# A change to a kernel

A Trainium2 kernel in Tile for eight cores. Each change is traced through the code before it is run; then its result is given, and at the end why.

## The inputs

From the reference program:

~~~python
kernel_name = 'mk_macaron_d2_jaxref_r4_8c5c6d'
~~~

The reference program's inputs, by name, type and shape, before any split over the cores:

~~~text
L0_attn_x: bfloat16 [8, 512, 256]
L0_attn_wq: bfloat16 [256, 256]
L0_attn_wk: bfloat16 [256, 256]
L0_attn_wv: bfloat16 [256, 256]
L0_attn_in_proj_w: bfloat16 [768, 256]
L0_attn_in_proj_b: bfloat16 [768]
L0_attn_out_w: bfloat16 [256, 256]
L0_attn_out_b: bfloat16 [256]
L0_ffn_Wg: bfloat16 [256, 8]
L0_ffn_W1: bfloat16 [8, 256, 1024]
L0_ffn_b1: bfloat16 [8, 1024]
L0_ffn_W2: bfloat16 [8, 1024, 256]
L0_ffn_b2: bfloat16 [8, 256]
L1_attn_w_q: bfloat16 [16, 256, 64]
L1_attn_w_k: bfloat16 [16, 256, 64]
L1_attn_w_v: bfloat16 [16, 256, 64]
L1_attn_w_o: bfloat16 [1024, 256]
L1_ffn_gate_w: bfloat16 [16, 256]
L1_ffn_w1: bfloat16 [16, 256, 128]
L1_ffn_w2: bfloat16 [16, 128, 256]
L1_ffn_w3: bfloat16 [16, 256, 128]
L1_ffn_ws1: bfloat16 [256, 256]
L1_ffn_ws2: bfloat16 [256, 256]
L1_ffn_ws3: bfloat16 [256, 256]
~~~

## The kernel

This version passes the check below. Parts that the changes do not touch are left out, as marked.

~~~python
import numpy as np
from concourse import mybir
import concourse.bass as bass
F32 = mybir.dt.float32
F16 = mybir.dt.float16
BF = mybir.dt.bfloat16
ALU = mybir.AluOpType
ACTF = mybir.ActivationFunctionType
AX = mybir.AxisListType
PE = mybir.EngineType.PE
def input_shard_spec():
    return {"L0_attn_x": (("core_a", "core_b", "hbm"), None, None)}
def _tables():
    i = np.arange(128, dtype=np.float32)
    theta = (np.float32(10000.0) ** (np.float32(-2.0) * (i - np.float32(1.0)) / np.float32(256))).astype(np.float32)
    ang = (theta[:, None] * np.arange(512, dtype=np.float32)[None, :]).astype(np.float32)
    cos = np.cos(ang.astype(np.float64)).astype(np.float32)
    sin = np.sin(ang.astype(np.float64)).astype(np.float32)
    r, c = np.arange(64), np.arange(128)
    big = np.float32(-60000.0)
    pA, mA = np.zeros((128, 2, 128), np.float32), np.zeros((128, 2, 128), np.float32)
    for t in range(2):
# ... lines 23 to 29 left out
class K:
    def __init__(self, tc, ins, outs):
        self.tc, self.nc, self.ins, self.out = tc, tc.nc, ins, outs[0]
    def load_first(self):
        nc, cp, ins = self.nc, self.cp, self.ins
        x_in = ins["L0_attn_x"]
        xbf = self.hq.tile([128, 4, 256], BF, name="xbf", tag="h4")
        for i in range(4):
            nc.sync.dma_start(out=xbf[:, i, :], in_=x_in[0, i * 128:(i + 1) * 128, :])
        nc.scalar.preload_act_table(ACTF.Gelu)
        cos, sin, eye, pA, pB, mA, mB = _tables()
        c = np.arange(128)
        self.t = {}
        for n, arr in (("eye", eye), ("cos", cos), ("sin", sin), ("pA", pA), ("pB", pB), ("mA", mA), ("mB", mB),
                       ("hm", (c[:, None] // 32 % 2 == np.arange(2)[None, :])), ("blk", (c[:, None] // 16 == c[None, :] // 16)), ("sel8", (c[:, None] == 16 * np.arange(8)[None, :]))):
            self.t[n] = nc.inline_tensor(np.ascontiguousarray(arr.astype(np.float32)), name="t_" + n)
        self.idh = cp.tile([128, 128], F16, name="idh")
        self.idb = cp.tile([128, 128], BF, name="idb")
        self.id8 = cp.tile([8, 8], F32, name="id8")
        self.blk = cp.tile([128, 128], BF, name="blk")
        self.sel8 = cp.tile([128, 8], F32, name="sel8")
        nc.gpsimd.dma_start(out=self.idh[:], in_=self.t["eye"][:])
        nc.gpsimd.dma_start(out=self.idb[:], in_=self.t["eye"][:])
        self.wg = cp.tile([128, 2, 8], BF, name="wg")
        nc.scalar.dma_start(out=self.wg[:], in_=ins["L0_ffn_Wg"].rearrange("(k p) e -> p k e", p=128))
        b1n = self.hq.tile([64, 128], BF, name="b1n", tag="h5")
        nc.scalar.dma_start(out=b1n[:], in_=ins["L0_ffn_b1"].rearrange("e (m f) -> (e m) f", f=128))
        nc.scalar.dma_start(out=self.id8[:], in_=self.t["eye"][0:8, 0:8])
        nc.gpsimd.dma_start(out=self.blk[:], in_=self.t["blk"][:])
        nc.scalar.dma_start(out=self.sel8[:], in_=self.t["sel8"][:])
        self.mhalf = cp.tile([128, 4], F32, name="mhalf")
        nc.vector.memset(self.mhalf[:], -0.5)
        self.ones_b = cp.tile([128, 128], BF, name="ones_b")
        nc.vector.memset(self.ones_b[:], 1.0)
        self.ones_f = cp.tile([128, 128], F32, name="ones_f")
        nc.vector.memset(self.ones_f[:], 1.0)
        self.w1 = [self.hq.tile([128, 2, 2, 1024], BF, name="w1", tag="a%d" % j) for j in range(4)]
        self.w2 = self.bw.tile([128, 8, 8, 256], BF, name="w2", tag="w2")
        self.b2 = cp.tile([8, 256], BF, name="b2")
        for e in range(4):
            nc.sync.dma_start(out=self.w1[e // 2][:, e % 2], in_=ins["L0_ffn_W1"][e].rearrange("(k p) f -> p k f", p=128))
        self.x = cp.tile([128, 4, 256], F32, name="x")
        for i in range(4):
            nc.vector.tensor_copy(self.x[:, i, :], xbf[:, i, :])
        self.b1T = cp.tile([128, 64], F32, name="b1T")
        ps = self.pt.tile([128, 1024], BF, name="psb1", tag="T")
        nc.tensor.transpose(ps[:, 0:64], b1n[:], self.idb[0:64, 0:64])
        nc.vector.tensor_copy(self.b1T[:], ps[:, 0:64])
    def load_dma2(self, after):
        nc, cp, ins = self.nc, self.cp, self.ins
        for e in range(4, 8):
            d = nc.sync.dma_start(out=self.w1[e // 2][:, e % 2], in_=ins["L0_ffn_W1"][e].rearrange("(k p) f -> p k f", p=128))
            if e == 4:
                self.tc.add_manual_dep(d.ins, after.ins.name, mybir.DependencyInfo(mybir.DependencyClass.Sync, mybir.DependencyReason.DATA),
                                       reason="loads start behind the score exchange")
        nc.sync.dma_start(out=self.b2[:], in_=ins["L0_ffn_b2"][:, :])
        self.cos = cp.tile([128, 512], F32, name="cos")
        self.sin = cp.tile([128, 2, 512], F32, name="sin")
        self.pA = cp.tile([128, 2, 128], BF, name="pA")
        self.pB = cp.tile([128, 64], BF, name="pB")
        self.mA = cp.tile([128, 2, 128], BF, name="mA")
        self.mB = cp.tile([128, 64], BF, name="mB")
        nc.sync.dma_start(out=self.cos[:], in_=self.t["cos"][:])
        nc.sync.dma_start(out=self.sin[:], in_=self.t["sin"].rearrange("p (s c) -> p s c", s=2))
        nc.gpsimd.dma_start(out=self.pA[:], in_=self.t["pA"].rearrange("p (s c) -> p s c", s=2))
        nc.gpsimd.dma_start(out=self.pB[:], in_=self.t["pB"][:])
        nc.gpsimd.dma_start(out=self.mA[:], in_=self.t["mA"].rearrange("p (s c) -> p s c", s=2))
        nc.gpsimd.dma_start(out=self.mB[:], in_=self.t["mB"][:])
        self.va = cp.tile([128, 4, 16, 32], F16, name="va")
        nc.gpsimd.memset(self.va[:], 1.0)
        self.hm = cp.tile([128, 2], F32, name="hm")
        nc.gpsimd.dma_start(out=self.hm[:], in_=self.t["hm"][:])
        self.wn = wn = {}
        for n in ("wq", "wk", "wv"):
            wn[n] = self.sp.tile([128, 2, 256], BF, name="n" + n)
            nc.sync.dma_start(out=wn[n][:], in_=ins["L0_attn_" + n].rearrange("(p two) i -> p two i", two=2))
        self.ipn = self.sp.tile([128, 6, 256], BF, name="ipn")
        nc.sync.dma_start(out=self.ipn[:], in_=ins["L0_attn_in_proj_w"].rearrange("(m p) i -> p m i", p=128))
        self.own = self.sp.tile([128, 2, 256], BF, name="own")
        nc.sync.dma_start(out=self.own[:], in_=ins["L0_attn_out_w"].rearrange("(m p) i -> p m i", p=128))
        self.bn = self.sp.tile([1, 2, 256], BF, name="bn")
        nc.sync.dma_start(out=self.bn.rearrange("p a d -> p (a d)")[:], in_=ins["L0_attn_in_proj_b"][0:512].unsqueeze(0))
        self.vb = cp.tile([1, 256], BF, name="vb")
        nc.sync.dma_start(out=self.vb[:], in_=ins["L0_attn_in_proj_b"][512:768].unsqueeze(0))
        self.ob = cp.tile([1, 256], BF, name="ob")
        nc.sync.dma_start(out=self.ob[:], in_=ins["L0_attn_out_b"][:].unsqueeze(0))
        for e in range(8):
            nc.sync.dma_start(out=self.w2[:, e], in_=ins["L0_ffn_W2"][e].rearrange("(m p) d -> p m d", p=128))
        self.gwn = self.sp.tile([16, 256], BF, name="gwn")
        nc.sync.dma_start(out=self.gwn[:], in_=ins["L1_ffn_gate_w"][:, :])
    def reload_w1(self):
        nc, ins = self.nc, self.ins
        self.w1 = [self.bw.tile([128, 2, 2, 1024], BF, name="w1", tag="h%d" % j) for j in range(4)]
        for e in range(8):
            nc.sync.dma_start(out=self.w1[e // 2][:, e % 2], in_=ins["L0_ffn_W1"][e].rearrange("(k p) f -> p k f", p=128))
    def load_ffn1(self):
        nc, ins = self.nc, self.ins
        F = [self.bw.tile([128, 4096], BF, name="fw", tag="h%d" % j) for j in range(4)]
# ... lines 128 to 131 left out
        for t, n in ((self.s1, "ws1"), (self.s3, "ws3"), (self.s2, "ws2")):
            nc.sync.dma_start(out=t, in_=ins["L1_ffn_" + n].rearrange("(k p) f -> p k f", p=128))
        for e4 in range(4):
            sl = slice(4 * e4, 4 * e4 + 4)
            for t, n in ((self.f1, "w1"), (self.f3, "w3")):
                for dk in range(2):
                    nc.sync.dma_start(out=t[:, sl, dk, :], in_=ins["L1_ffn_" + n][sl, dk * 128:(dk + 1) * 128, :].rearrange("e p f -> p e f"))
            nc.sync.dma_start(out=self.f2[:, sl], in_=ins["L1_ffn_w2"][sl].rearrange("e p d -> p e d"))
    def load_attn1(self):
        nc, ins = self.nc, self.ins
        A = self.bw.tile([128, 16384], BF, name="aww", tag="w2")
        self.aw = {}
        for i, n in enumerate(("q", "k", "v")):
            t = A[:, 2048 * i:2048 * (i + 1)].rearrange("p (k h c) -> p k h c", k=2, c=64)
            for dk in range(2):
                nc.sync.dma_start(out=t[:, dk], in_=ins["L1_attn_w_" + n][:, dk * 128:(dk + 1) * 128, :].rearrange("h p c -> p h c"))
            self.aw[n] = t
        self.awo = A[:, 6144:8192].rearrange("p (k d) -> p k d", d=256)
        nc.sync.dma_start(out=self.awo, in_=ins["L1_attn_w_o"].rearrange("(k p) d -> p k d", p=128))
    def prep_attn0(self):
        nc, cp = self.nc, self.cp
        self.wT = {}
        owp = self.sp.tile([128, 2, 16, 32], BF, name="owp")
        nc.vector.memset(owp[:], 0.0)
        nc.gpsimd.tensor_copy(owp[:, :, :, 0:16], self.own.rearrange("p m (h d) -> p m h d", d=16)[:])
        for n in ("wq", "wk", "wv"):
            ps = self.pt.tile([128, 2, 2, 128], BF, name="psw", tag="T")
# ... lines 159 to 161 left out
            t = cp.tile([128, 2, 2, 128], BF, name="T" + n)
# ... lines 163 to 165 left out
        for qi, n in enumerate(("q", "k")):
            t = cp.tile([128, 2, 16, 32], BF, name="ip" + n)
            nc.vector.memset(t[:], 0.0)
            ps = self.pt.tile([128, 2, 2, 128], BF, name="psw", tag="T")
# ... lines 170 to 176 left out
        t = cp.tile([128, 2, 256], BF, name="ipv")
        ps = self.pt.tile([128, 2, 2, 128], BF, name="psw", tag="T")
# ... lines 179 to 184 left out
        t = cp.tile([128, 4, 256], BF, name="owT")
        ps = self.pt.tile([128, 4, 2, 128], BF, name="psw2", tag="T")
# ... lines 187 to 192 left out
        self.brow = cp.tile([1, 2, 16, 32], BF, name="brow")
# ... lines 194 to 199 left out
        self.gwT = cp.tile([128, 2, 16], BF, name="gwT")
        ps = self.pt.tile([128, 2, 16], BF, name="psg", tag="T")
# ... lines 202 to 204 left out
    def ln_hl(self, lo=True, keep=False, sp=None, xhT=None):
        nc, sp = self.nc, sp or self.sp
        xn = sp.tile([128, 4, 256], F32, name="xn", tag="xn") if lo or keep else None
        xh = sp.tile([128, 4, 256], F16, name="xh", tag="xh")
        if xhT is None:
            xhT = sp.tile([128, 2, 512], F16, name="xhT", tag="xhT")
        st = sp.tile([128, 4, 6], F32, name="st", tag="st")
        mv = sp.tile([128, 4, 2], F32, name="mv", tag="mv")
        ve = sp.tile([128, 4], F32, name="ve", tag="ve")
        rs = sp.tile([128, 4], F32, name="rs", tag="rs")
        nb = sp.tile([128, 4], F32, name="nb", tag="nb")
        if lo:
            xl = sp.tile([128, 4, 256], F16, name="xl", tag="xl")
            xlT = sp.tile([128, 2, 512], F16, name="xlT", tag="xlT")
        for i in range(4):
            h = slice(i, i + 1)
            nc.vector.bn_stats(out=st[:, i, :], in_=self.x[:, i, :])
            nc.vector.bn_aggr(out=mv[:, i, :], in_=st[:, i, :])
            nc.vector.tensor_scalar(out=ve[:, h], in0=mv[:, i, 1:2], scalar1=1e-5, scalar2=None, op0=ALU.add)
            nc.gpsimd.tensor_tensor(out=rs[:, h], in0=ve[:, h], in1=self.mhalf[:, h], op=ALU.pow)
        for i in range(4):
# ... lines 226 to 232 left out
            ps = self.pt.tile([128, 2, 128], F16, name="psxh", tag="T")
            for dk in range(2):
                nc.tensor.transpose(ps[:, dk, :], xh[:, i, dk * 128:(dk + 1) * 128], self.idh[:])
            (nc.scalar.copy if i % 2 == 0 and lo else nc.vector.tensor_copy)(xhT[:, :, i * 128:(i + 1) * 128], ps[:])
            if lo:
                nc.vector.scalar_tensor_tensor(out=nb[:, h], in0=mv[:, i, 0:1], scalar=-1.0, in1=rs[:, h], op0=ALU.mult, op1=ALU.mult)
                nc.scalar.activation(xn[:, i, :], self.x[:, i, :], ACTF.Identity, scale=rs[:, h], bias=nb[:, h])
        if lo:
            for i in range(4):
                nc.vector.tensor_tensor(out=xl[:, i, :], in0=xn[:, i, :], in1=xh[:, i, :], op=ALU.subtract)
                ps = self.pt.tile([128, 2, 128], F16, name="psxl", tag="T")
                for dk in range(2):
# ... lines 245 to 247 left out
        if keep:
            r1 = sp.tile([128, 4], F32, name="r1", tag="r1")
            nc.vector.tensor_scalar(out=r1[:], in0=rs[:], scalar1=1.0, scalar2=None, op0=ALU.add)
            for i in range(4):
                nc.scalar.activation(xn[:, i, :], self.x[:, i, :], ACTF.Identity, scale=r1[:, i:i + 1], bias=nb[:, i:i + 1])
        return xn, xhT
    def ln_fast(self, keep=False):
        nc, sp, tc = self.nc, self.sp, self.tc
        E = mybir.EngineType
        xs = sp.tile([128, 4, 256], F32, name="xn", tag="xn") if keep else None
        xh = sp.tile([128, 4, 256], F16, name="xh", tag="xh")
        xhT = sp.tile([128, 2, 512], F16, name="xhT", tag="xhT")
        st = sp.tile([128, 4, 6], F32, name="st", tag="st")
        mv = sp.tile([128, 4, 2], F32, name="mv", tag="mv")
        ve, rs, nb, r1 = (sp.tile([128, 4], F32, name=n, tag=n) for n in ("ve", "rs", "nb", "r1"))
        def head(i):
            h = slice(i, i + 1)
            nc.vector.bn_stats(out=st[:, i, :], in_=self.x[:, i, :])
            nc.vector.bn_aggr(out=mv[:, i, :], in_=st[:, i, :])
            nc.vector.tensor_scalar(out=ve[:, h], in0=mv[:, i, 1:2], scalar1=1e-5, scalar2=None, op0=ALU.add)
            nc.gpsimd.tensor_tensor(out=rs[:, h], in0=ve[:, h], in1=self.mhalf[:, h], op=ALU.pow)
        def mid(i):
            h = slice(i, i + 1)
            nc.vector.scalar_tensor_tensor(out=nb[:, h], in0=mv[:, i, 0:1], scalar=-1.0, in1=rs[:, h], op0=ALU.mult, op1=ALU.mult)
            nc.scalar.activation(xh[:, i, :], self.x[:, i, :], ACTF.Identity, scale=rs[:, h], bias=nb[:, h])
        def tail(i):
            ps = self.pt.tile([128, 2, 128], F16, name="psxh", tag="T")
            for dk in range(2):
                nc.tensor.transpose(ps[:, dk, :], xh[:, i, dk * 128:(dk + 1) * 128], self.idh[:])
            nc.vector.tensor_copy(xhT[:, :, i * 128:(i + 1) * 128], ps[:])
        with tc.manual_schedule(engines={PE, E.DVE, E.Pool, E.Activation}):
            for f, i in ((head, 0), (head, 1), (head, 2), (mid, 0), (head, 3), (mid, 1), (mid, 2), (tail, 0), (mid, 3), (tail, 1), (tail, 2), (tail, 3)):
                f(i)
            if keep:
                nc.vector.tensor_scalar(out=r1[:], in0=rs[:], scalar1=1.0, scalar2=None, op0=ALU.add)
                for i in range(4):
                    nc.scalar.activation(xs[:, i, :], self.x[:, i, :], ACTF.Identity, scale=r1[:, i:i + 1], bias=nb[:, i:i + 1])
        return xs, xhT
    def topk(self, xhT, xlT, res):
        nc, sp, tc = self.nc, self.sp, self.tc
        pk = self.pk
        zl = pk.tile([8, 512], F32, name="zl", tag="K")
# ... lines 290 to 294 left out
        ST = sp.tile([8, 512], F32, name="ST", tag="ST")
        nc.scalar.activation(ST[:], zl[:], ACTF.Tanh, scale=0.5)
        nc.vector.tensor_scalar(out=ST[:], in0=ST[:], scalar1=0.5, scalar2=0.5, op0=ALU.mult, op1=ALU.add)
        Sm = sp.tile([128, 32], F32, name="Sm", tag="Sm")
        nc.scalar.dma_start(out=Sm[:], in_=ST.rearrange("e (c j) -> e c j", j=32)[:])
# ... lines 300 to 305 left out
        Sp = pk.tile([128, 4, 8], F32, name="Sp", tag="K")
        for i in range(4):
            nc.tensor.transpose(Sp[:, i, :], ST[:, i * 128:(i + 1) * 128], self.id8[:])
        S = sp.tile([128, 4, 8], F32, name="S", tag="S")
        nc.vector.tensor_copy(S[:], Sp[:])
        thr = sp.tile([128, 1], F32, name="thr", tag="thr")
# ... lines 312 to 314 left out
        NIT = 24
        for it in range(NIT):
            cmp = sp.tile([128, 256], BF, name="cmp", tag="cmp")
            cn = sp.tile([128, 1], BF, name="cn", tag="cn")
            with nc.allow_low_precision(reason="counts up to 256 are exact"):
                ci = nc.vector.tensor_scalar(out=cmp[:], in0=evf[:], scalar1=thr[:, 0:1], scalar2=None, op0=ALU.is_ge, op1=ALU.add, accum_out=cn[:])
            if it == 0:
                self.cmp0 = ci
            tot = pk.tile([128, 1], F32, name="tot", tag="K")
            nc.tensor.matmul(tot[:], lhsT=self.blk[:], rhs=cn[:], start=True, stop=True)
            u = sp.tile([128, 1], F32, name="u", tag="u")
            last = it == NIT - 1
            s = 2.0 ** -(it + 2) if not last else 2.0 ** -(it + 1)
            nc.vector.tensor_scalar(out=u[:], in0=tot[:], scalar1=1023.5, scalar2=2.0 * s if not last else s, op0=ALU.is_ge, op1=ALU.mult)
            nc.vector.scalar_tensor_tensor(out=thr[:], in0=u[:], scalar=-s, in1=thr[:], op0=ALU.add, op1=ALU.add)
            yield
        t8 = sp.tile([128, 8], F32, name="t8", tag="t8")
        nc.vector.tensor_scalar(out=t8[:], in0=self.sel8[:], scalar1=thr[:, 0:1], scalar2=None, op0=ALU.mult)
        tb = pk.tile([128, 8], F32, name="tb", tag="K")
        nc.tensor.matmul(tb[:], lhsT=self.ones_f[:], rhs=t8[:], start=True, stop=True)
        tbs = sp.tile([128, 8], F32, name="tbs", tag="tbs")
        nc.vector.tensor_copy(tbs[:], tb[:])
        coef = sp.tile([128, 4, 8], F32, name="coef", tag="coef")
        nc.vector.tensor_tensor(out=coef[:], in0=S[:], in1=tbs.unsqueeze(1).to_broadcast([128, 4, 8]), op=ALU.is_ge)
        nc.vector.scalar_tensor_tensor(out=coef[:], in0=coef[:], scalar=0.5, in1=S[:], op0=ALU.mult, op1=ALU.mult)
        coefh = sp.tile([128, 4, 8], F16, name="coefh", tag="coefh")
        nc.vector.tensor_copy(coefh[:], coef[:])
        yield
        ctp = pk.tile([8, 4, 128], F16, name="ctp", tag="K")
        for i in range(4):
            nc.tensor.transpose(ctp[:, i, :], coefh[:, i, :], self.idh[:])
        cT = sp.tile([8, 4, 128], F16, name="cT", tag="cT")
        nc.vector.tensor_copy(cT[:], ctp[:])
        res["coef"], res["cT"] = coef, cT
        yield
    def ffn0(self, first):
        nc, sp, tc = self.nc, self.sp, self.tc
        with tc.psum_pool(name="pt", bufs=2, reuse_waits="tile") as self.pt, tc.psum_pool(name="pk", bufs=1, reuse_waits="tile") as self.pk, \
                tc.psum_pool(name="ph", bufs=3, reuse_waits="tile") as ph, tc.psum_pool(name="po", bufs=2, reuse_waits="tile") as po:
            if first:
                self.load_first()
            else:
                tc.keep_in_program_order(nc.scalar.preload_act_table(ACTF.Gelu))
            xhT, xlT = self.ln_hl()
            res = {}
            tk = self.topk(xhT, xlT, res)
            hs = []
            blk = 0
            prep = self.prep_attn0() if first else None
            psn = lambda shape, dt, name: ph.tile(shape, dt, name=name, tag="H")
            pipes = []
            ml = [[(g, i) for g in range(4)] for i in range(2)]
            def w2tile(i):
                psb = self.pk.tile([128, 256], F32, name="psb", tag="K")
                nc.tensor.matmul(psb[:], lhsT=res["cT"][:, i, :], rhs=self.b2[:], start=True, stop=True)
                for e in range(8):
                    ps = (po.tile([128, 256], F32, name="pso", tag="O") if e % 2 or first else ph.tile([128, 256], F32, name="pso", tag="H"))
                    for m in range(8):
                        nc.tensor.matmul(ps[:], lhsT=hs[e][:, m, i * 128:(i + 1) * 128], rhs=self.w2[:, e, m, :], start=m == 0, stop=m == 7)
                    if e == 0:
                        nc.vector.tensor_tensor(out=self.x[:, i, :], in0=psb[:], in1=self.x[:, i, :], op=ALU.add)
                    nc.vector.scalar_tensor_tensor(out=self.x[:, i, :], in0=ps[:], scalar=res["coef"][:, i, e:e + 1], in1=self.x[:, i, :],
                                                   op0=ALU.mult, op1=ALU.add)
                    if first and i == 0:
                        next(prep, None)
                    elif first and e > 1:
                        if e < 7 or i == 3:
                            next(pipes[-1], None)
                    elif len(pipes) > 1:
                        next(pipes[-2], None)
                    if first and (i == 2 and e > 3 or i == 3 and e > 2):
                        q = ml[i - 2]
                        if q:
                            self.mpair(*q.pop(0), [psn([128, 2, 256], F32, "psm") for _ in range(2)])
                if first:
                    g = self.pipe(i, psn if i < 3 else None)
                    next(g)
                    if i == 3:
                        next(pipes[-1], None)
                    pipes.append(g)
            E = mybir.EngineType
            with tc.manual_schedule(engines={PE, E.SP, E.DVE, E.Pool} if first else {PE}):
                for e in range(8):
                    h = (self.bw if first and e < 4 else self.hq).tile([128, 8, 512], BF, name="h%d" % e, tag=("h%d" if first or e > 3 else "a%d") % e)
                    for m in range(8):
                        ps = ph.tile([128, 512], F32, name="psh", tag="H")
                        for dk in range(2):
                            nc.tensor.matmul(ps[:], lhsT=self.w1[e // 2][:, e % 2, dk, m * 128:(m + 1) * 128], rhs=xhT[:, dk, :], start=dk == 0, stop=dk == 1)
                        nc.scalar.activation(h[:, m, :], ps[:], ACTF.Gelu, bias=self.b1T[:, e * 8 + m:e * 8 + m + 1])
                        blk += 1
                        if blk in (2, 8) or (blk >= 13 and blk % 2):
                            next(tk, None)
                        if first and blk == 16:
                            self.load_dma2(self.cmp0)
                    hs.append(h)
                for _ in tk:
                    pass
                if not first:
                    self.load_ffn1()
                w2tile(0)
            with tc.manual_schedule(engines={PE}):
                if first:
                    for _ in prep:
                        pass
                    tc.keep_in_program_order(nc.scalar.preload_act_table_set("natural_log_exp_and_others"))
                    self.setup_attn0()
                for i in range(1, 4):
                    w2tile(i)
            if first:
                self.pipe3 = pipes[-1]
    def setup_attn0(self):
        ap, hq = self.ap, self.hq
        self.qh, self.ql, self.kk = (hq.tile([128, 2, 4, 512], F16, name=n, tag="a%d" % j) for j, n in enumerate(("qh", "ql", "kk")))
        om = hq.tile([128, 2, 2048], F16, name="om", tag="a3")
        self.oT = om[:, 0].rearrange("p (g t) -> p g t", g=4)
        self.Ms = om[:, 1].rearrange("p (g i c) -> p g i c", g=4, i=4)
        self.nc.gpsimd.memset(om[:, 1], 0.0)
    def pipe(self, i, psn):
        nc, sp, ap = self.nc, self.sp, self.ap
        t = slice(i * 128, (i + 1) * 128)
        T = lambda shape, dt, n: ap.tile(shape, dt, name=n, tag=n)
        st, mv, ve, rs, nb = (T([128, w], F32, "L" + n) for n, w in (("st", 6), ("mv", 2), ("ve", 1), ("rs", 1), ("nb", 1)))
        tt = sp.tile([128, 4, 2, 128], F32, name="tt", tag="xn")
        tv = sp.tile([128, 2, 2, 128], F32, name="tv", tag="xh")
        tx = sp.tile([128, 2, 2, 128], F32, name="tx", tag="xl")
        xn, xh, xl = tx[:, 0].rearrange("p a b -> p (a b)"), T([128, 256], F16, "Lxh"), T([128, 256], F16, "Lxl")
        nc.vector.bn_stats(out=st[:], in_=self.x[:, i, :])
        nc.vector.bn_aggr(out=mv[:], in_=st[:])
        nc.vector.tensor_scalar(out=ve[:], in0=mv[:, 1:2], scalar1=1e-5, scalar2=None, op0=ALU.add)
        nc.gpsimd.tensor_tensor(out=rs[:], in0=ve[:], in1=self.mhalf[:, 0:1], op=ALU.pow)
        nc.vector.tensor_scalar(out=xh[:], in0=self.x[:, i, :], scalar1=mv[:, 0:1], scalar2=rs[:], op0=ALU.subtract, op1=ALU.mult)
        nc.vector.scalar_tensor_tensor(out=nb[:], in0=mv[:, 0:1], scalar=-1.0, in1=rs[:], op0=ALU.mult, op1=ALU.mult)
        nc.scalar.activation(xn, self.x[:, i, :], ACTF.Identity, scale=rs[:], bias=nb[:])
        nc.vector.tensor_tensor(out=xl[:], in0=xn, in1=xh[:], op=ALU.subtract)
        yield
        psn = psn or self.psn3
        xT = T([128, 2, 2, 128], F16, "LxT")
        for a, src in enumerate((xh, xl)):
            ps = psn([128, 2, 128], F16, "psxT")
            for dk in range(2):
# ... lines 455 to 458 left out
        for n in ("wq", "wk", "wv"):
            ps = psn([128, 2, 128], F32, "psr")
            terms = [(a, dk) for a in range(2 if n != "wv" else 1) for dk in range(2)]
            for eo in range(2):
                for c, (a, dk) in enumerate(terms):
                    nc.tensor.matmul(ps[:, eo, :], lhsT=self.wT[n][:, dk, eo, :], rhs=xT[:, a, dk, :], start=c == 0, stop=c == len(terms) - 1)
            t1, t2 = {"wq": (tt[:, 0], tt[:, 1]), "wk": (tt[:, 2], tt[:, 3]), "wv": (tv[:, 0], tv[:, 1])}[n]
            cosb = self.cos[:, t].unsqueeze(1).to_broadcast([128, 2, 128])
            if n == "wv":
# ... lines 468 to 472 left out
                yv = T([128, 2, 128], F16, "yv")
                nc.gpsimd.tensor_tensor(out=yv[:], in0=t1, in1=t2, op=ALU.add)
                y[n] = (yv,)
            else:
                yf, yh, yl = T([128, 2, 128], F32, "yf" + n), T([128, 2, 128], BF, "yh" + n), T([128, 2, 128], BF, "yl" + n)
                nc.vector.tensor_tensor(out=t1, in0=ps[:], in1=cosb, op=ALU.mult)
                for eo in range(2):
                    nc.vector.tensor_tensor(out=t2[:, eo, :], in0=ps[:, 1 - eo, :], in1=self.sin[:, eo, t], op=ALU.mult)
                (nc.vector if i == 3 else nc.gpsimd).tensor_tensor(out=yf[:], in0=t1, in1=t2, op=ALU.add)
                nc.scalar.copy(yh[:], yf[:])
                (nc.vector if i == 3 else nc.gpsimd).tensor_tensor(out=yl[:], in0=yf[:], in1=yh[:], op=ALU.subtract)
                y[n] = (yh, yl)
            yield
        for a, (n, src) in enumerate((("q", "wq"), ("k", "wk"))):
            w = self.wT["ip" + n].rearrange("p e h d -> p e (h d)")
            ps = psn([128, 4, 128], F32, "psq")
# ... lines 489 to 500 left out
            else:
                th, tl = T([128, 4, 128], F16, "th"), T([128, 4, 128], F16, "tl")
                nc.scalar.copy(th[:], ps[:])
                for x in range(2):
                    if i == 3 and x == 1:
                        nc.vector.tensor_scalar(out=self.qh[:, x, :, t], in0=th[:], scalar1=self.hm[:, x:x + 1], scalar2=None, op0=ALU.mult)
                    else:
# ... lines 508 to 513 left out
        ps = psn([128, 256], F32, "psv")
# ... lines 515 to 519 left out
    def mpair(self, g, i, ps):
        nc = self.nc
        N = (i + 1) * 128
        rr = [slice(64 * a, 64 * a + 64) for a in range(2)]
        for x in range(2):
            for a, r in enumerate(rr):
                nc.tensor.matmul(ps[a][:, x, 0:N], lhsT=self.qh[r, x, g, i * 128:(i + 1) * 128], rhs=self.kk[r, 0, g, 0:N], start=x == 0, stop=False, skip_group_check=True)
        for t in range(2):
            c0 = i * 128 + 64 * t
            for x in range(2):
                for a, r in enumerate(rr):
                    nc.tensor.matmul(ps[a][:, x, c0:c0 + 64], lhsT=self.mA[r, t, :], rhs=self.mB[r, :], start=False, stop=True, skip_group_check=True)
        for a in range(2):
            c0 = 64 * a + 16
            nc.vector.tensor_reduce(out=self.Ms[:, g, i, c0:c0 + 33:32], in_=ps[a][:, :, 0:N], axis=AX.X, op=ALU.max, negate=True)
    def mtile(self, g, i, x, ps):
        nc = self.nc
        N = (i + 1) * 128
        for a in range(2):
            r = slice(64 * a, 64 * a + 64)
            nc.tensor.matmul(ps[:, a, 0:N], lhsT=self.qh[r, x, g, i * 128:(i + 1) * 128], rhs=self.kk[r, 0, g, 0:N], start=True, stop=True)
        for t in range(2):
            for a in range(2):
                r = slice(64 * a, 64 * a + 64)
                c0 = i * 128 + 64 * t
                nc.tensor.matmul(ps[:, a, c0:c0 + 64], lhsT=self.mA[r, t, :], rhs=self.mB[r, :], start=False, stop=True, skip_group_check=True)
        c0 = 32 * x + 16
        nc.vector.tensor_reduce(out=self.Ms[:, g, i, c0:c0 + 65:64], in_=ps[:, :, 0:N], axis=AX.X, op=ALU.max, negate=True)
    def attn0(self):
        nc, sp, ap, tc = self.nc, self.sp, self.ap, self.tc
# ... lines 550 to 553 left out
        with tc.psum_pool(name="pa", bufs=3, reuse_waits="tile") as pa, tc.psum_pool(name="pb2", bufs=2, reuse_waits="tile") as pb:
            nps = [0]
            def psn3(shape, dt, name):
                nps[0] += 1
                return pb.tile(shape, dt, name=name, tag="po")
            self.psn3 = psn3
            def mtile(g, i, x):
                self.mtile(g, i, x, pa.tile([128, 2, 512], F32, name="psm", tag="A"))
                if i == 3 and x == 1:
                    pend_end.append([g, 2])
            def maxend(g):
                mt = pa.tile([128, 2, 1024], F16, name="mt", tag="A")
                for i in range(4):
                    nc.tensor.transpose(mt[:, 0, i * 128:(i + 1) * 128], Ms[:, g, i, :], self.idh[:])
                for x in range(2):
                    nc.vector.scalar_tensor_tensor(out=ql[x][:, g, :], in0=mt[:, 0, 0:512], scalar=self.hm[:, x:x + 1], in1=ql[x][:, g, :], op0=ALU.mult, op1=ALU.add)
            acc = {}
            def pv(g, kt, Ps):
                q0 = kt * 128
                if kt == 0:
                    acc[g] = pb.tile([128, 512], F32, name="po", tag="po")
                po = acc[g]
                for j in range(4):
                    nc.tensor.matmul(po[32 * j:32 * j + 32, q0:512], lhsT=va[:, kt, g * 4 + j, :], rhs=Ps[j % 2][:, j // 2, q0:512],
                                     start=kt == 0, stop=kt == 3, tile_position=(0, 32 * j), skip_group_check=True)
                if g == 3:
                    sl = slice(q0, q0 + 128)
                    UL = ap.tile([128, 2, 128], F32, name="U", tag=("th", "tl")[kt % 2])
                    U, L = UL[:, 0], UL[:, 1]
                    nc.vector.tensor_copy(U, po[:, sl])
                    nc.vector.stream_shuffle(L, U, [16] * 32)
                    nc.scalar.activation(L, L, ACTF.Ln)
                    nc.scalar.activation(L, L, ACTF.Exp, scale=-1.0)
                    nc.vector.tensor_tensor(out=oT[:, g, sl], in0=U, in1=L, op=ALU.mult)
                elif kt == 3:
                    L = ap.tile([128, 512], F32, name="L", tag="R")
                    nc.vector.stream_shuffle(L[:], po[:], [16] * 32)
                    nc.scalar.activation(L[:], L[:], ACTF.Ln)
                    nc.scalar.activation(L[:], L[:], ACTF.Exp, scale=-1.0)
                    nc.vector.tensor_tensor(out=oT[:, g, :], in0=po[:], in1=L[:], op=ALU.mult)
            def outp(i):
                ps = pa.tile([128, 256], F32, name="psx", tag="A")
                for g in range(4):
                    nc.tensor.matmul(ps[:], lhsT=oT[:, g, i * 128:(i + 1) * 128], rhs=self.wT["ow"][:, g, :], start=g == 0, stop=False)
                nc.tensor.matmul(ps[:], lhsT=self.ones_b[0:1, :], rhs=self.ob[:], start=False, stop=True)
                nc.vector.tensor_tensor(out=self.x[:, i, :], in0=ps[:], in1=self.x[:, i, :], op=ALU.add)
            def ptile(g, kt, jj):
                q0 = kt * 128
                ps = pa.tile([128, 2, 512], F32, name="pss", tag="A")
                for n, (kt_, qt_) in enumerate(((kh, qh[jj]), (kl, qh[jj]), (kh, ql[jj]))):
                    for a in range(2):
                        r = slice(64 * a, 64 * a + 64)
# ... lines 606 to 612 left out
                P = self.hq.tile([128, 2, 512], BF, name="P", tag="h%d" % (4 + nP[0] % 4))
# ... lines 614 to 616 left out
            pend_end = []
            early = [(g, 2, jj) for g in range(2) for jj in range(2)]
            mlist = [(0, 3, 0), (0, 3, 1)] + [(g, i, jj) for g in range(1, 4) for i in (2, 3) for jj in range(2) if (g, i) != (1, 2)]
            nP = [0]
            plist = [(g, kt, jj) for g in range(4) for kt in range(4) for jj in range(2)]
            def nextm():
                if mlist:
                    mtile(*mlist.pop(0))
                for e in pend_end:
                    e[1] -= 1
                if pend_end and (pend_end[0][1] <= 0):
                    maxend(pend_end.pop(0)[0])
            with tc.manual_schedule(engines={PE}):
                for k, m in enumerate(early):
                    mtile(*m)
                    if k >= 2:
                        next(self.pipe3, None)
                for _ in self.pipe3:
                    pass
                for n in range(2):
                    nextm()
                maxend(pend_end.pop(0)[0])
                prev, cur = None, []
                for n, (g, kt, jj) in enumerate(plist):
                    cur.append(ptile(g, kt, jj))
                    nextm()
                    if jj == 1:
                        if prev is not None:
                            pv(*prev)
                            if g == 3 and kt > 1:
                                outp(kt - 2)
                        prev, cur = (g, kt, cur), []
# ... lines 649 to 651 left out
    def ffn1(self, last=False, xT=None):
        nc, sp, fp, tc = self.nc, self.sp, self.fp, self.tc
        with tc.psum_pool(name="pt", bufs=1 if last else 2, reuse_waits="tile") as self.pt, tc.psum_pool(name="pf", bufs=2, reuse_waits="tile") as pf, \
                tc.psum_pool(name="py", bufs=1, reuse_waits="tile") as py:
            self.ffn1_body(pf, py, last, xT)
    def ffn1_last(self, pf, py, xT, cbc, order, gate_exp):
        nc, fp, tc = self.nc, self.fp, self.tc
        for pi, (i0, i1) in enumerate(((0, 3), (3, 4))):
            T = (i1 - i0) * 128
            t = slice(128 * i0, 128 * i1)
            yp = py.tile([128, 2 - pi, 512], F32, name="yp", tag="Y%d" % pi)
            pend = []
            def second(n, a2, w2):
                for i in range(i1 - i0):
                    nc.tensor.matmul(yp[:, i // 2, (i % 2) * 256:(i % 2) * 256 + 256], lhsT=a2[:, i * 128:(i + 1) * 128], rhs=w2,
                                     start=n == 0 and i % 2 == 0, stop=n == len(order) - 1, skip_group_check=True)
            for n, (kind, e) in enumerate(order):
                p1 = pf.tile([128, T], F32, name="p1", tag="P1")
                p3 = pf.tile([128, T], F32, name="p3", tag="P3")
# ... lines 671 to 674 left out
                sg = fp.tile([128, T], BF, name="sgh", tag="sg")
                with tc.issue_after(gate_exp.ins):
                    nc.scalar.activation(sg[:], p1[:], ACTF.Silu)
                a = fp.tile([128, T], BF, name="ah", tag="a")
                nc.vector.tensor_tensor(out=a[:], in0=p3[:], in1=sg[:], op=ALU.mult)
                if kind == "e":
                    a2 = fp.tile([128, T], BF, name="a2h", tag="a2")
                    (nc.gpsimd if e % 4 and e < 14 else nc.vector).tensor_tensor(out=a2[:], in0=a[:], in1=cbc[:, e, t], op=ALU.mult)
                    pend.append((n, a2, self.f2[:, e, :]))
                else:
# ... lines 685 to 689 left out
            xo = self.op.tile([128, 2 * T], BF, name="xo%d" % pi)
            nc.vector.scalar_tensor_tensor(out=xo[:], in0=yp.rearrange("p a b -> p (a b)")[:, 0:2 * T], scalar=0.5,
                                           in1=self.x.rearrange("p i d -> p (i d)")[:, 256 * i0:256 * i1], op0=ALU.mult, op1=ALU.add)
            every = self.op.tile([128, 8, 2 * T], BF, name="every%d" % pi)
            with tc.collective(replica_groups=[list(range(8))], shared_outs=[every[:]], sems=1) as cc:
# ... lines 695 to 697 left out
            for r in range(8):
                (nc.scalar if r % 2 and pi else nc.sync).dma_start(out=self.out[r, t].rearrange("(i p) d -> p i d", p=128),
                                                                   in_=every[:, r, :].rearrange("p (i d) -> p i d", d=256))
    def ffn1_body(self, pf, py, last, xT):
        nc, sp, fp, tc = self.nc, self.sp, self.fp, self.tc
# ... lines 703 to 705 left out
        zl = self.pt.tile([128, 4, 16], F32, name="zl1", tag="T")
# ... lines 707 to 709 left out
        T = lambda n, sh=[128, 4, 16], dt=F32: sp.tile(sh, dt, name=n, tag=n)
# ... lines 711 to 715 left out
        sm = T("g_sm", [128, 4])
        nc.vector.tensor_reduce(out=sm[:], in_=ze[:], axis=AX.X, op=ALU.add)
        nc.vector.reciprocal(sm[:], sm[:])
        sc = T("g_sc")
# ... lines 720 to 725 left out
        gc = T("g_gc", [128, 16])
        nc.vector.tensor_reduce(out=gc[:], in_=gr.rearrange("p i a b -> p (i a) b")[:], axis=AX.X, op=ALU.add)
        nc.vector.tensor_scalar(out=gc[:], in0=gc[:], scalar1=1.5, scalar2=None, op0=ALU.is_lt)
        ms = T("g_ms")
# ... lines 730 to 738 left out
        ctp = self.pt.tile([16, 4, 128], BF, name="ctp1", tag="T")
# ... lines 740 to 743 left out
        cd = self.dp.tile([16, 512], BF, name="cd", tag="cd")
        nc.sync.dma_start(out=cd[:], in_=cT[:])
        cbc = self.cbp.tile([128, 16, 512], BF, name="cbc", tag="cbc")
        for e in range(16):
            nc.sync.dma_start(out=cbc[:, e, :], in_=cd[e:e + 1, :].to_broadcast([128, 512]))
        order = [("s", 0), ("s", 1)] + [("e", e) for e in range(16)]
        def second(n, a2, w2, tiles=range(4)):
            for i in tiles:
                nc.tensor.matmul(ypa[:, i // 2, (i % 2) * 256:(i % 2) * 256 + 256], lhsT=a2[:, i * 128:(i + 1) * 128], rhs=w2,
                                 start=n == 0 and i % 2 == 0, stop=n == len(order) - 1, skip_group_check=True)
        if last:
            self.ffn1_last(pf, py, xT, cbc, order, gate_exp)
            return
        ypa = py.tile([128, 2, 512], F32, name="ypa", tag="Y")
        pend = []
        for n, (kind, e) in enumerate(order):
            p1 = pf.tile([128, 512], F32, name="p1", tag="P1")
            p3 = pf.tile([128, 512], F32, name="p3", tag="P3")
# ... lines 762 to 767 left out
            sg = fp.tile([128, 512], BF, name="sg", tag="sg")
            with tc.issue_after(gate_exp.ins):
                nc.scalar.activation(sg[:], p1[:], ACTF.Silu)
            a = fp.tile([128, 512], BF, name="a", tag="a")
            nc.vector.tensor_tensor(out=a[:], in0=p3[:], in1=sg[:], op=ALU.mult)
            if kind == "e":
                a2 = fp.tile([128, 512], BF, name="a2", tag="a2")
                (nc.gpsimd if e % 4 and e < 14 else nc.vector).tensor_tensor(out=a2[:], in0=a[:], in1=cbc[:, e, :], op=ALU.mult)
                pend.append((n, a2, self.f2[:, e, :]))
            else:
# ... lines 778 to 780 left out
        with tc.manual_schedule(engines={PE}):
            for p in pend[:-2]:
                second(*p)
            for i in (0, 2, 1, 3):
                for p in pend[-2:]:
                    second(*p, tiles=(i,))
                nc.vector.scalar_tensor_tensor(out=self.x[:, i, :], in0=ypa[:, i // 2, (i % 2) * 256:(i % 2) * 256 + 256], scalar=0.5,
                                               in1=self.x[:, i, :], op0=ALU.mult, op1=ALU.add)
    def attn1(self):
        nc, sp, ap, tc = self.nc, self.sp, self.ap, self.tc
        aw = {n: self.aw[n].rearrange("p k h c -> p k (h c)") for n in ("q", "k", "v")}
        qk = {n: ap.tile([128, 8, 512], BF, name="a1" + n) for n in ("q", "k")}
        v = ap.tile([128, 4, 1040], BF, name="a1v")
        v4 = v.rearrange("p i (h c) -> p i h c", c=65)
        nc.gpsimd.memset(v4[:, :, :, 64:65], 1.0)
        zn = ap.tile([128, 4, 1024], BF, name="zn")
        lall = ap.tile([128, 16, 4], F32, name="lall")
        zT = ap.tile([128, 8, 512], BF, name="zT")
        cnt = ap.tile([128, 2], F32, name="cnt")
        flag = ap.tile([1, 1], mybir.dt.int32, name="flag")
# ... lines 801 to 803 left out
        with tc.psum_pool(name="pa", bufs=2, reuse_waits="tile") as pa, tc.psum_pool(name="pl", bufs=2, reuse_waits="tile") as pb, \
                tc.psum_pool(name="pz", bufs=2, reuse_waits="tile") as pz:
            pos, Ps = {}, {}
            def proj(n, m):
                ps = pz.tile([128, 512], F32, name="psq1", tag="po")
                for dk in range(2):
                    nc.tensor.matmul(ps[:], lhsT=aw[n][:, dk, m * 128:(m + 1) * 128], rhs=xT[:, dk, :], start=dk == 0, stop=dk == 1)
                (nc.scalar.copy if m == 0 and n == "k" else nc.vector.tensor_copy)(qk[n][:, m, :], ps[:])
            def vproj(c, i):
                ps = pz.tile([128, 512], F32, name="psv1", tag="po")
                for dk in range(2):
                    nc.tensor.matmul(ps[:], lhsT=xT[:, dk, i * 128:(i + 1) * 128], rhs=aw["v"][:, dk, c * 512:(c + 1) * 512], start=dk == 0, stop=dk == 1)
                nc.vector.tensor_copy(v4[:, i, c * 8:(c + 1) * 8, 0:64], ps.rearrange("p (h c) -> p h c", c=64)[:])
            def score(n):
                hp, kt = n // 4, n % 4
                ps = pa.tile([128, 2, 512], F32, name="pss1", tag="A")
                for j in range(2):
                    r = slice(64 * j, 64 * j + 64)
                    nc.tensor.matmul(ps[:, j, :], lhsT=qk["k"][r, hp, kt * 128:(kt + 1) * 128], rhs=qk["q"][r, hp, :], start=True, stop=True)
                Ps[n] = self.Pp.tile([128, 2, 512], BF, name="P", tag="P")
                nc.scalar.activation(Ps[n][:], ps[:], ACTF.Exp, scale=0.125)
            def pv(n):
                hp, kt = n // 4, n % 4
                P = Ps.pop(n)
                for j in range(2):
                    h = hp * 2 + j
                    if kt == 0:
                        pos[h] = pb.tile([128, 4, 65], F32, name="po1", tag="Z")
# ... lines 832 to 835 left out
                    if kt == 3:
                        R = ap.tile([128, 4], F32, name="R", tag="R%d" % j)
# ... lines 838 to 840 left out
            def turn(hp):
                ps = pz.tile([128, 4, 128], BF, name="pszt", tag="po")
                for i in range(4):
                    nc.tensor.transpose(ps[:, i, :], zn[:, i, hp * 128:(hp + 1) * 128], self.idb[:])
                nc.vector.tensor_copy(zT[:, hp, :], ps.rearrange("p i c -> p (i c)")[:])
            def zmm(i, m):
                nc.tensor.matmul(psz[i // 2][:, i % 2, :], lhsT=zT[:, m, i * 128:(i + 1) * 128], rhs=self.awo[:, m, :], start=m == 0 and i % 2 == 0, stop=m == 7,
                                 skip_group_check=True)
# ... lines 849 to 851 left out
            with tc.manual_schedule(engines={PE}):
# ... lines 853 to 858 left out
                for n in range(32):
                    if n < 30:
                        score(n + 2)
                    if n == 31:
                        psz[1] = pa.tile([128, 2, 256], F32, name="psz1", tag="A")
# ... lines 864 to 872 left out
                    if n == 25:
                        psz[0] = pz.tile([128, 2, 256], F32, name="psz0", tag="po")
# ... lines 875 to 887 left out
            g = ap.tile([128, 64], BF, name="g")
# ... lines 889 to 892 left out
            pc = pz.tile([1, 2], F32, name="pc", tag="po")
            nc.tensor.matmul(pc[:], lhsT=self.ones_f[:, 0:1], rhs=cnt[:], start=True, stop=True)
            cs = ap.tile([1, 1], F32, name="cs")
# ... lines 896 to 910 left out
    def outproj(self, pz, zT, xs):
        nc = self.nc
        for i in range(4):
            ps = pz.tile([128, 256], F32, name="psz", tag="Z")
            for m in range(8):
                nc.tensor.matmul(ps[:], lhsT=zT[:, m, i * 128:(i + 1) * 128], rhs=self.awo[:, m, :], start=m == 0, stop=m == 7)
            nc.vector.tensor_tensor(out=self.x[:, i, :], in0=ps[:], in1=xs[:, i, :], op=ALU.add)
    def attn1_max(self, qk, v, zT):
        nc, tc = self.nc, self.tc
        q, k, z = (t.rearrange("p m t -> p (m t)") for t in (qk["q"], qk["k"], zT))
        with tc.psum_pool(name="fs", bufs=2) as fs, tc.psum_pool(name="ft", bufs=2) as ft, tc.psum_pool(name="fo", bufs=2) as fo, tc.sbuf_pool(name="fb", bufs=2) as fb:
            with tc.For_i(0, 8, 1) as hp:
                for j in range(2):
                    r = slice(64 * j, 64 * j + 64)
                    qb = fb.tile([64, 512], BF, name="fq", tag="q")
                    kb = fb.tile([64, 512], BF, name="fk", tag="k")
                    vb = fb.tile([128, 4, 64], BF, name="fv", tag="v")
                    zb = fb.tile([64, 512], BF, name="fz", tag="z")
# ... lines 929 to 931 left out
                    for i in range(4):
                        ps = fs.tile([128, 512], F32, name="fps", tag="S")
                        nc.tensor.matmul(ps[:], lhsT=qb[:, i * 128:(i + 1) * 128], rhs=kb[:], start=True, stop=True)
                        m = fb.tile([128, 1], F32, name="fm", tag="m")
                        nc.vector.tensor_reduce(out=m[:], in_=ps[:], axis=AX.X, op=ALU.max)
                        nc.vector.tensor_scalar(out=m[:], in0=m[:], scalar1=-0.125, scalar2=None, op0=ALU.mult)
                        P = fb.tile([128, 512], BF, name="fP", tag="P")
                        l = fb.tile([128, 1], F32, name="fl", tag="l")
# ... lines 940 to 942 left out
                        pt = ft.tile([128, 4, 128], BF, name="fpt", tag="T")
                        for kt in range(4):
                            nc.tensor.transpose(pt[:, kt, :], P[:, kt * 128:(kt + 1) * 128], self.idb[:])
                        PT = fb.tile([128, 4, 128], BF, name="fPT", tag="PT")
                        nc.vector.tensor_copy(PT[:], pt[:])
                        po = fo.tile([64, 128], F32, name="fpo", tag="O")
# ... lines 949 to 952 left out
    def run(self):
        tc, nc = self.tc, self.nc
        with tc.sbuf_pool(name="cp", bufs=1) as self.cp, tc.sbuf_pool(name="sp", bufs=1) as self.sp, \
                tc.tile_pool(name="dp", bufs=1, space=bass.MemoryType.DRAM) as self.dp:
            self.ev = self.cp.tile([128, 8, 32], F32, name="ev")
            with tc.sbuf_pool(name="bw", bufs=1, reuse_waits="tile") as self.bw:
                self.layers()
# ... lines 960 to 976 left out
def kernel(tc, ins, outs):
    K(tc, ins, outs).run()
~~~

## The check

Each version is built for the chip and then run in the instruction-level simulator with its race detector on. The run must end, and the outputs must be finite and agree with the reference within bounds. A version can fail by a data race, a semaphore race, a deadlock, NaN or inf, wrong values, a read of memory that it has not written, or a refusal by the build. The simulator fills memory that was never written with NaN and refuses most reads of bytes that still belong to an earlier tile. Tile gives a tile its slot at its first write; tiles of one tag take their slots in the order in which the code first writes them, while other ready work may be reordered; a deadlock over slots is found when the kernel is built.

## Change 1, to the kernel above

~~~diff
--- before.py
+++ after.py
@@ -82,6 +82,7 @@
             if e == 4:
                 self.tc.add_manual_dep(d.ins, after.ins.name, mybir.DependencyInfo(mybir.DependencyClass.Sync, mybir.DependencyReason.DATA),
                                        reason="loads start behind the score exchange")
+        nc.sync.dma_start(out=self.w2[:, 0], in_=ins["L0_ffn_W2"][0].rearrange("(m p) d -> p m d", p=128))
         nc.sync.dma_start(out=self.b2[:], in_=ins["L0_ffn_b2"][:, :])
         self.cos = cp.tile([128, 512], F32, name="cos")
         self.sin = cp.tile([128, 2, 512], F32, name="sin")
@@ -113,7 +114,7 @@
         nc.sync.dma_start(out=self.vb[:], in_=ins["L0_attn_in_proj_b"][512:768].unsqueeze(0))
         self.ob = cp.tile([1, 256], BF, name="ob")
         nc.sync.dma_start(out=self.ob[:], in_=ins["L0_attn_out_b"][:].unsqueeze(0))
-        for e in range(8):
+        for e in range(1, 8):
             nc.sync.dma_start(out=self.w2[:, e], in_=ins["L0_ffn_W2"][e].rearrange("(m p) d -> p m d", p=128))
         self.gwn = self.sp.tile([16, 256], BF, name="gwn")
         nc.sync.dma_start(out=self.gwn[:], in_=ins["L1_ffn_gate_w"][:, :])
@@ -368,12 +369,13 @@
                 psb = self.pk.tile([128, 256], F32, name="psb", tag="K")
                 nc.tensor.matmul(psb[:], lhsT=res["cT"][:, i, :], rhs=self.b2[:], start=True, stop=True)
                 for e in range(8):
-                    ps = (po.tile([128, 256], F32, name="pso", tag="O") if e % 2 or first else ph.tile([128, 256], F32, name="pso", tag="H"))
-                    for m in range(8):
+                    if e:
+                        ps = (po.tile([128, 256], F32, name="pso", tag="O") if e % 2 or first else ph.tile([128, 256], F32, name="pso", tag="H"))
+                    for m in range(8 if e else 0):
                         nc.tensor.matmul(ps[:], lhsT=hs[e][:, m, i * 128:(i + 1) * 128], rhs=self.w2[:, e, m, :], start=m == 0, stop=m == 7)
                     if e == 0:
                         nc.vector.tensor_tensor(out=self.x[:, i, :], in0=psb[:], in1=self.x[:, i, :], op=ALU.add)
-                    nc.vector.scalar_tensor_tensor(out=self.x[:, i, :], in0=ps[:], scalar=res["coef"][:, i, e:e + 1], in1=self.x[:, i, :],
+                    nc.vector.scalar_tensor_tensor(out=self.x[:, i, :], in0=ps[:] if e else Y[:, i, :], scalar=res["coef"][:, i, e:e + 1], in1=self.x[:, i, :],
                                                    op0=ALU.mult, op1=ALU.add)
                     if first and i == 0:
                         next(prep, None)
@@ -406,6 +408,16 @@
                             next(tk, None)
                         if first and blk == 16:
                             self.load_dma2(self.cmp0)
+                        if blk in (43, 48, 53, 58):
+                            i = (blk - 43) // 5
+                            if i == 0:
+                                Y = sp.tile([128, 4, 256], F32, name="Y", tag="xn")
+                            ps = po.tile([128, 256], F32, name="pso", tag="O")
+                            for m2 in range(8):
+                                nc.tensor.matmul(ps[:], lhsT=hs[0][:, m2, i * 128:(i + 1) * 128], rhs=self.w2[:, 0, m2, :], start=m2 == 0, stop=m2 == 7)
+                            ypend = (i, ps)
+                        if blk in (45, 50, 55, 60):
+                            nc.vector.tensor_copy(Y[:, ypend[0], :], ypend[1][:])
                     hs.append(h)
                 for _ in tk:
                     pass
@@ -627,10 +639,12 @@
                 if pend_end and (pend_end[0][1] <= 0):
                     maxend(pend_end.pop(0)[0])
             with tc.manual_schedule(engines={PE}):
-                for k, m in enumerate(early):
+                for _ in range(4):
+                    next(self.pipe3)
+                mtile(*early[0])
+                next(self.pipe3)
+                for m in early[1:]:
                     mtile(*m)
-                    if k >= 2:
-                        next(self.pipe3, None)
                 for _ in self.pipe3:
                     pass
                 for n in range(2):
~~~

### Trace

**Step 1. The hunks, in order.**
- `load_dma2`, first hunk: a DMA on the sync queue into `self.w2[:, 0]` (tag "w2", pool `bw`), after the `w1` loads and before `b2`.
- `load_dma2`, second hunk: the later `w2` loop becomes `range(1, 8)`.
- `w2tile`: for `e == 0`, no `pso` tile and no matmuls. The accumulate reads `Y[:, i, :]` in place of `ps[:]`.
- `ffn0` block loop: at `blk` 43, 48, 53, 58 eight matmuls into a `pso` tile (pool `po`, tag "O", 2 slots). At 45, 50, 55, 60 a copy into `Y`, an SBUF tile [128, 4, 256] F32 in `sp` under tag "xn".
- `attn0`: `pipe3` is advanced four times, then `mtile(*early[0])`, then one more advance, then the other early tiles.

**Step 2. Is `w2[:, 0]` written before its first new read?** The load is traced at `blk == 16`, and the first reader is the matmul at `blk == 43`. `load_dma2` still writes all eight slices: 0 in the new line, 1 to 7 in the loop. Tile derives the semaphore wait from the tile access. In the pass with `first` false no load occurs; the printed `load_attn1` is the other user of tag "w2", and the order of calls in `layers` is left out. This place closes for the first pass on the new `dma_start` line.

**Step 3. Are the new matmuls legal and their inputs ready?** `hs[0]` is appended after block 8, so at `blk == 43` it exists. Shapes: `lhsT` is [128, 128], `rhs` is [128, 256] BF, and the output is 256 fp32, or 1 KiB, within one bank. The group uses `start=m2 == 0` and `stop=m2 == 7`, with its own tile. The first trip has i = 0 at 43 and its copy at 45; a middle trip has i = 2 at 53 and copy at 55; the last has i = 3 at 58 and copy at 60. One `pso` is live at a time against two slots. The name `ps` is rebound after the activation of that block was issued, so the h path is unaffected. VectorE reading PSUM and writing SBUF is legal, as the Trainium skill's PSUM page states. This closes.

**Step 4. Does `Y` get its slot?** Pool `sp` has `bufs=1`, so tag "xn" has a single slot. Its earlier holder is `xn` of `ln_hl`, last read by the `xl` subtraction (`keep` is false), ahead of the h blocks. `Y` is 4 × 256 × 4 = 4096 bytes per partition, the same as `xn`, so there is no growth. `Y` can be written at block 45. The names are closure-correct: `w2tile` runs after `Y` is bound.

**Step 5. When is `Y` released?** Reads are at `e == 0` of `w2tile(0)`, `w2tile(1)`, `w2tile(2)` and `w2tile(3)`. The slot is thus free only after the VectorE accumulate of `w2tile(3)`, on `x[:, 3, :]`. That accumulate follows the `psb` add for i = 3, which needs the `psb` matmul that opens `w2tile(3)` on TensorE.

**Step 6. Who takes tag "xn" next?** In the first pass, `pipe` has `tt = sp.tile([128, 4, 2, 128], F32, name="tt", tag="xn")`, also 4096 bytes. Its first write is not in the stage that runs up to the first `yield`: that stage writes `tx` (tag "xl"), `xh`, `xl` and small tiles. It is in a later stage: `nc.vector.tensor_tensor(out=t1, in0=ps[:], in1=cosb, op=ALU.mult)` with `t1 = tt[:, 0]`.

**Step 7. When does pipe 0 reach that stage?**
- `w2tile(0)`: creates pipe 0 and runs its first stage at the end. `tt` is untouched.
- `w2tile(1)`: the accumulate at `e == 0` reads `Y[:, 1]`. At `e == 4`, `next(pipes[-1], None)` runs the `wq` stage, which writes `tt[:, 0]`; at `e == 5` the `wk` stage writes `tt[:, 2]`; at `e == 6` comes `wv`.
- `w2tile(2)` and `w2tile(3)` then still read `Y[:, 2]` and `Y[:, 3]`.

So the first write of `tt` must wait for a read of `Y` that lies two tiles later in the code. The question is whether that wait can be satisfied by reordering.

**Step 8. Can VectorE alone untie it?** The second block is `tc.manual_schedule(engines={PE})`, so VectorE work may move. The `w2tile(3)` accumulate could go ahead of the `tt` write on VectorE, but its `psb` matmul is on TensorE, whose order is fixed. TensorE must therefore get through everything of `w2tile(1)` and `w2tile(2)` without `tt`.

**Step 9. Can TensorE get there?** The `psr` tiles of `wq` and `wk` come from `ph`, tag "H", 3 slots. Each is read by the VectorE multiplies that write `t1` and `t2`, so both stay held while `tt` has no slot. At most one H slot remains. Then `w2tile(2)` at `e == 4` calls `mpair` with two H tiles, and `mpair`'s matmuls write both `ps[0]` and `ps[1]` before either is reduced. Two slots are needed and one can be free. TensorE stops there, before `w2tile(3)`.

There is an earlier stop as well: `y[n] = (yh, yl)` for `wq` and `wk` is made from `tt`, and the q and k projections follow in the same pipe. Their exact operands are in left-out lines, but the H count does not need them.

**Step 10. The cycle.** `tt` waits for the release of `Y`; the release waits for the i = 3 accumulate; that waits for the `psb` matmul of `w2tile(3)`; TensorE reaches it only after `mpair` of `w2tile(2)`; `mpair` waits for H slots held by readers that write `tt`. The cycle is closed without a schedule choice.

**Step 11. `attn0`.** `pipe3` has had one advance, in `w2tile(3)`. The new code makes five more without a default, so at least six yields are needed; four are printed, and most of lines 489 to 519 are left out, as are lines 455 to 458. It stays open and comes later than step 10 in any case. `early[0]` is (0, 2, 0), whose keys end at 384, written by pipes 0 to 2.

**Step 12. Weighing.** The load, the new matmuls and the copies hold up. The fault of step 10 is certain in the first `ffn0`: the one-slot tag "xn" is lent to a `Y` that outlives the first writes of `tt`. No stale data would be read, since Tile makes the writer wait. The forecast is a slot deadlock, found when the kernel is built.

Verdict before the run: it deadlocks (chance of passing: 4 in 100).

### Result

The version deadlocked.

~~~text
concourse.bass_interp.DeadlockException: Deadlock detected!
Tile w1_1749 (needed by I-1754, InstDMACopy from kernel.py::125) is waiting for a slot of tag 'h1' of pool 'bw' (bufs=1); all of that tag's slots are held by h1_302.
Tile w1_1750 (needed by I-1756, InstDMACopy from kernel.py::125) is waiting for a slot of tag 'h2' of pool 'bw' (bufs=1); all of that tag's slots are held by h2_398.
Tile w1_1751 (needed by I-1758, InstDMACopy from kernel.py::125) is waiting for a slot of tag 'h3' of pool 'bw' (bufs=1); all of that tag's slots are held by h3_463.
Tile aww_3972 (needed by I-3973, InstDMACopy from kernel.py::148) is waiting for a slot of tag 'w2' of pool 'bw' (bufs=1); all of that tag's slots are held by w2_154.
Tile fw_3219 (needed by I-3226, InstDMACopy from kernel.py::139) is waiting for a slot of tag 'h0' of pool 'bw' (bufs=1); all of that tag's slots are held by w1_1748.
Tile tt_973 (needed by I-1065, InstTensorTensor from kernel.py::490) is waiting for a slot of tag 'xn' of pool 'sp' (bufs=1); all of that tag's slots are held by Y_622.
If the tiles on a line above must be live at the same time, raise bufs= for their tag or give some of them another tag.
Core 0, ins I-1066, InstTensorTensor from kernel.py::492 deadlocked waiting for instruction I-1065, InstTensorTensor from kernel.py::490 to start in instruction I-1066
Core 0, ins I-1067, InstTensorTensor from kernel.py::492 deadlocked waiting for instruction I-1065, InstTensorTensor from kernel.py::490 to start in instruction I-1067
Core 0, ins I-1067, InstTensorTensor from kernel.py::492 deadlocked waiting for instruction I-1066, InstTensorTensor from kernel.py::492 to start in instruction I-1067
Core 0, ins I-1068, InstTensorTensor from kernel.py::493 deadlocked waiting for instruction I-1065, InstTensorTensor from kernel.py::490 to complete in instruction I-1068
[cut]
~~~

## Trying a fix

Step 10 found this fault: `tt_973`, wanted by I-1065 for the single "xn" slot of pool `sp`, is its `tt`, and the holder `Y_622` is its `Y`. A repair must end all reads of `Y` before `pipe` writes `tt`; doing so needs no added space.

~~~diff
--- before.py
+++ after.py
@@ -376,5 +376,6 @@
                     if e == 0:
                         nc.vector.tensor_tensor(out=self.x[:, i, :], in0=psb[:], in1=self.x[:, i, :], op=ALU.add)
-                    nc.vector.scalar_tensor_tensor(out=self.x[:, i, :], in0=ps[:] if e else Y[:, i, :], scalar=res["coef"][:, i, e:e + 1], in1=self.x[:, i, :],
+                    else:
+                        nc.vector.scalar_tensor_tensor(out=self.x[:, i, :], in0=ps[:], scalar=res["coef"][:, i, e:e + 1], in1=self.x[:, i, :],
                                                    op0=ALU.mult, op1=ALU.add)
                     if first and i == 0:
@@ -422,4 +423,7 @@
                 for _ in tk:
                     pass
+                for i in range(4):
+                    nc.vector.scalar_tensor_tensor(out=self.x[:, i, :], in0=Y[:, i, :], scalar=res["coef"][:, i, 0:1], in1=self.x[:, i, :],
+                                                   op0=ALU.mult, op1=ALU.add)
                 if not first:
                     self.load_ffn1()
~~~

The four accumulates from `Y` now follow the drained `tk` and precede `w2tile(0)`. They need only `coef`, `Y` and `x`, so no later TensorE work holds the "xn" slot. Each term is still added once; `psb` is added after it, which changes only fp32 rounding. No tile or byte is added. The remaining risk is a fault hidden in the new `attn0` order, whose left-out lines cannot be counted, or in the second pass. Chance of passing: 86 in 100.

The patched version passed the check.

The run confirms that the "xn" cycle is gone and that the new `attn0` order holds in the checker; no chip ran it. The patch cures the fault and keeps the early matmuls. In the first pass VectorE's fixed order now puts all four accumulates ahead of its work in `w2tile(0)`. "A repair must end all reads of `Y`" is too strong: storage of its own for `Y` would also break that wait.

## Why change 1 failed

The deciding rule is the builder's: a slot passes to the next tile of its tag only after its holder's last access. With `bufs=1`, reads of `Y` that wait on later TensorE work therefore hold up `tt`, and `manual_schedule(engines={PE})` leaves TensorE no way round. The original kernel had no `Y`: the slot was free once `xn` of `ln_hl` had been read, ahead of every `pipe`.

On a chip. The build stops while the instructions are being ordered, so no program exists and nothing reaches a chip.

The trace in hindsight. Steps 6 to 8 decided it: the order of reads of `Y` against the first write of `tt` is the pair to compare.

Step 9 is false in "TensorE stops there", meaning `mpair` in `w2tile(2)` at `e == 4`. Before that call, `next(pipes[-1], None)` runs pipe 1's `wq` stage at `e == 4`. The `yield` in the left-out lines 455 to 458 runs twice, for `xh` and for `xl`; `wk` at `e == 5` is then behind `mpair`. By the `H` count alone, with two slots held by pipe 0, pipe 1's `wq` `psr` would take the third and `mpair` would find none. Step 10's "`mpair` waits for H slots" misplaces the stop likewise; the cycle stands. The earlier stop at the q projection, which step 9 mentions, rests on left-out lines; if its matmuls read `y["wq"]`, as the loop's `src` suggests, TensorE likely stops already there, ahead of that `mpair`.

Step 11's open doubt about the `pipe3` advances is settled for the checker: the patched version keeps those calls without a default and passes.

To carry over. When a new tile borrows a one-slot tag, find the next tile of that tag, including inside generators advanced between loop trips. Check that the new tile's last read can run before that tile's first write. A read that comes later in the code can still move ahead, unless something it needs is held behind that write, as happens where one engine's order is fixed.
